# A change to a kernel

A Trainium2 kernel in raw Bass. Each change is traced through the code before it is run; then its result is given, and at the end why.

## The inputs

From the reference program:

~~~python
kernel_name = 'mk_gnn_ffn_d4_gnn_r8_af9ec4'
~~~

The reference program's inputs, by name, type and shape:

~~~text
x: float32 [384, 512]
src: int32 [6144]
dst: int32 [6144]
L0_gnn_Wv: float32 [512, 512]
L0_gnn_bv: float32 [512]
L0_gnn_Ww: float32 [1024, 1024]
L0_gnn_bw: float32 [1024]
L0_gnn_Wa: float32 [128, 1]
L0_gnn_ba: float32 [1]
L0_gnn_gamma: float32 [512]
L0_gnn_beta: float32 [512]
L1_gnn_W0: float32 [512, 512]
L1_gnn_b0: float32 [512]
L1_gnn_W1: float32 [512, 512]
L1_gnn_b1: float32 [512]
L1_gnn_W2: float32 [512, 512]
L1_gnn_b2: float32 [512]
L1_gnn_gn_weight: float32 [512]
L1_gnn_gn_bias: float32 [512]
L1_gnn_gn_mean_scale: float32 [512]
L1_ffn_w_up: float32 [256, 512]
L1_ffn_w_down: float32 [512, 256]
L2_gnn_W: float32 [512, 512]
L2_gnn_b: float32 [512]
L2_ffn_w_gating: float32 [512, 6]
L2_ffn_gamma: float32 [512]
L2_ffn_w1: float32 [6, 512, 256]
L2_ffn_w2: float32 [6, 256, 512]
L3_gnn_W_self: float32 [512, 512]
L3_gnn_W_neigh: float32 [512, 512]
L3_gnn_bias: float32 [512]
L3_gnn_gamma: float32 [512]
L3_gnn_beta: float32 [512]
L3_ffn_gate_w: float32 [64, 512]
L3_ffn_gate_b: float32 [64]
L3_ffn_w1: float32 [64, 512, 256]
L3_ffn_w3: float32 [64, 512, 256]
L3_ffn_w2: float32 [64, 256, 512]
~~~

## The kernel

This version passes the check below. Parts that the changes do not touch are left out, as marked.

~~~python
from contextlib import ExitStack
import concourse.bass as bass
from concourse import mybir
N = 384
D = 512
E = 6144
P = 128
NT = N // P
KD = D // P
ET = E // P
H = 8
HD = D // H
HW = 2 * HD
HV = HD + 1
F1 = 256
E2, F2 = 6, 256
E3, F3 = 64, 256
G3, TOPG, K3 = 8, 4, 8
ROUTED_SCALE = 2.5
LN_EPS = 1e-5
EPS = 1e-5
NEG = -3.0e38
NEG_FLOOR = -1.0e37
ROUND = 1.5 * 2.0 ** 23
SLOPE = 0.01
ROW = 2 * D + H
NGF = 15
# ... lines 28 to 35 stand in the diff
NWB, NWT = 11, 6
UPW, WROW = 2048, 3072
TOK = 512
CAP = 64
NOV = 8
OVER = 32
NTILE = E3 // 2 + NOV // 4
NOH = 4
NSM = 3
NXG = 4
f32 = mybir.dt.float32
bf16 = mybir.dt.bfloat16
f16 = mybir.dt.float16
f32r = mybir.dt.float32r
i32 = mybir.dt.int32
u32 = mybir.dt.uint32
SRC_PART = (slice(0, P * (NT - 1)), slice(P * (NT - 1), N))
NORMS = ("1", "3", "5", "6", "6b", "7", "8")
def nth(norm, tiles):
    return NT * NORMS.index(norm) + tiles
ALU = mybir.AluOpType
ACT = mybir.ActivationFunctionType
AX = mybir.AxisListType.X
def build(nc, a, out):
    ctx = ExitStack()
    with ctx:
        def sb(name, cols, dt=f32):
            return ctx.enter_context(nc.sbuf_tensor(name, [P, cols], dt))
        sems = {}
        def S(name):
            if name not in sems:
                sems[name] = ctx.enter_context(nc.semaphore(name))
            return sems[name]
        tab_src = nc.dram_tensor("tab_src", (N, ROW), f32, kind="Internal").ap()
        tab_dst = nc.dram_tensor("tab_dst", (N, ROW), f32, kind="Internal").ap()
        score = nc.dram_tensor("score", (N * N, H), f32, kind="Internal").ap()
        tok_tab = nc.dram_tensor("tok_tab", (TOK, D), f32, kind="Internal").ap()
        slot_tab = nc.dram_tensor("slot_tab", (N * E3, 4), i32, kind="Internal").ap()
        pick_out = nc.dram_tensor("pick_out", (N * K3, D), f32, kind="Internal").ap()
        with nc.sbuf_tensor("R1", [P, 18432], f32) as R1:
            pass
        sb("R1_before_spread", 17280)
        SPREAD = sb("R1_spread", NSM * N, f32r)
        with nc.sbuf_tensor("R2", [P, 18688], f32) as R2:
            pass
        sb("R2_before_results", 4608)
        RESULTS = sb("R2_results", 4 * D, f32r)
        sb("R2_after_results", 18688 - 4608 - 4 * D)
        WK = R1[:, 15360:18432]
        x_s = sb("x_s", NT * D)
        late = [sb(f"late{j}", n) for j, n in enumerate((3328, 3200, 3072))]
# ... lines 87 to 98 left out
        iota_h = sb("iota_h", N, f16)
        iota64 = sb("iota64", E3)
        fall48 = sb("fall48", 48)
        e_i = sb("e_i", 3 * ET, i32)
        e_f = sb("e_f", 4 * ET)
        e_h = sb("e_h", 2 * ET, f16)
        slot0 = sb("slot0", E3 * 4, i32)
        rest_rec = sb("rest_rec", 4, i32)
        most = sb("most", 1, i32)
        rec = sb("rec", NT * K3 * 4, i32)
        sm = sb("sm", 1536)
        smi = sb("smi", 32, u32)
        x3 = x_s[:, :].rearrange("p (t d) -> p t d", t=NT)
        xn3 = xn_s[:, :].rearrange("p (t d) -> p t d", t=NT)
        xT = xT_s[:, :].rearrange("p (k n) -> p k n", k=KD)
        cnt = cnt_s[:, :].rearrange("p (t n) -> p t n", t=NT)
        cntI = cntI_s[:, :].rearrange("p (t n) -> p t n", t=NT)
        src_i, dst_i, row_i = (e_i[:, j * ET:(j + 1) * ET] for j in range(3))
        src_f, dst_f, key_f, dup_f = (e_f[:, j * ET:(j + 1) * ET] for j in range(4))
        src_h, dst_h = e_h[:, 0:ET], e_h[:, ET:2 * ET]
        w_e3 = w_e[:, :].rearrange("p (t h) -> p t h", h=H)
        rec4 = rec[:, :].rearrange("p (t k c) -> p t k c", t=NT, k=K3)
        def r1(o, n, **kw):
            return R1[:, o:o + n]
        Ww = r1(0, 8192).rearrange("p (c n) -> p c n", c=8)
        Wv = r1(8192, 2048).rearrange("p (k n) -> p k n", k=KD)
        dup_s = R2[:, 1024:1536].bitcast(bf16)
        prod = [R2[:, 1536:2560], r1(ROW * NGD, 1024)]
        lsc = prod[0]
        ab = [R2[:, 2560 + ROW * j:2560 + ROW * j + ROW] for j in range(NT)] + [R2[:, 15384 + ROW * j:15384 + ROW * j + ROW] for j in range(NT)]
        oh_pe = R2[:, 5656:6040].bitcast(bf16).rearrange("p (s n) -> p s n", s=2)
        nodes_oh = r1(17464, 768).rearrange("p (s t e) -> p s t e", s=2, t=NT)
        ga = [r1(10240 + ROW * j, ROW) for j in range(7)] + [R2[:, 12288 + ROW * j:12288 + ROW * j + ROW] for j in range(3)]
        ga += [late[0][:, ROW * j:ROW * j + ROW] for j in range(3)] + [late[1][:, ROW * j:ROW * j + ROW] for j in range(2)]
        gd = [r1(ROW * j, ROW) for j in range(NGD)]
        mt = [r1(3072 * j, 3072).rearrange("p (n h) -> p n h", h=H) for j in range(NT)]
        mtf = [r1(3072 * j, 3072) for j in range(NT)]
        half_max = R2[:, 1024:2560]
        pT = [xT_s[:, 512 * j:512 * j + 512] for j in range(3)] + [r1(10240 + 512 * j, 512) for j in range(15)]
        wbuf = [r1(3072 * j, 3072) for j in range(5)] + [R2[:, 7680 + 3072 * j:10752 + 3072 * j] for j in range(3)] + [own[:, 0:3072] for own in late]
        w13 = [w[:, 0:2048].rearrange("p (k n) -> p k n", k=KD) for w in wbuf]
        w2e = [w[:, 2048:3072].rearrange("p (c n) -> p c n", c=2) for w in wbuf]
        L1W = R2[:, 0:6144].rearrange("p (l k n) -> p l k n", l=3, k=KD)
        F2W2 = R2[:, 0:6144].rearrange("p (e c n) -> p e c n", e=E2, c=2)
        F2W1 = R2[:, 6144:12288].rearrange("p (e k n) -> p e k n", e=E2, k=KD)
        L2W = R2[:, 12288:14336].rearrange("p (k n) -> p k n", k=KD)
        L3S = R2[:, 14336:16384].rearrange("p (k n) -> p k n", k=KD)
        L3N = R2[:, 16384:18432].rearrange("p (k n) -> p k n", k=KD)
        gateW = R2[:, 18432:18688].rearrange("p (k n) -> p k n", k=KD)
        B0 = 6144
        V = [R2[:, o:o + H * HV].rearrange("p (h c) -> p h c", c=HV) for o in (B0, B0 + H * HV, B0 + 5120)]
        wu = R2[:, B0 + 1536:B0 + 2560]
        wd = R2[:, B0 + 2560:B0 + 3584]
        bvr = R2[:, B0 + 3584:B0 + 4096]
        g0r = R2[:, B0 + 4096:B0 + 4608]
        b0r = R2[:, B0 + 4608:B0 + 5120]
# ... lines 155 to 160 stand in the diff
        ye = R2[:, 2560:4096].rearrange("p (t d) -> p t d", t=NT)
        yr = R2[:, 4096:5632].rearrange("p (t d) -> p t d", t=NT)
        xws = WK[:, 0:1536].rearrange("p (t d) -> p t d", t=NT)
        gT = WK[:, 1536:3072].rearrange("p (k n) -> p k n", k=KD)
        y6 = R2[:, 12288:13824].rearrange("p (t d) -> p t d", t=NT)
        ye7 = R2[:, 4096:5632].rearrange("p (t d) -> p t d", t=NT)
        hid = [WK[:, 768 * j:768 * j + 768].rearrange("p (c n) -> p c n", c=2) for j in range(2)]
        xg = [R2[:, D * j:D * j + D] for j in range(NXG)]
        xeT = [R2[:, 2048 + D * j:2048 + D * j + D].rearrange("p (k n) -> p k n", k=KD) for j in range(2)]
        act = [R2[:, 3072 + F3 * j:3072 + F3 * j + F3] for j in range(2)]
        hmid = [R2[:, 3584 + F3 * j:3584 + F3 * j + F3] for j in range(2)]
        hT = [R2[:, 4096 + F3 * j:4096 + F3 * j + F3].rearrange("p (c n) -> p c n", c=2) for j in range(2)]
        y_part = [[RESULTS[:, D * (2 * j + c):D * (2 * j + c) + D] for c in range(2)] for j in range(2)]
        spread = [SPREAD[:, N * j:N * j + N] for j in range(NSM)]
        rest_y, rest_oh = R2[:, 4608:5120], R2[:, 5120:5120 + N]
        slot_oh = [R2[:, 16896 + N // 2 * j:16896 + N // 2 * (j + 1)].bitcast(bf16).rearrange("p (t n) -> p t n", t=NT) for j in range(NOH)]
        first_oh = xg[0][:, 0:N].rearrange("p (t n) -> p t n", t=NT)
        b2r, b3r, g3r, be3r = (rows[:, D * j:D * j + D] for j in range(4))
        bcol = [cols[:, KD * j:KD * j + KD] for j in range(7)]
        xq = WK[:, 0:768].bitcast(bf16).rearrange("p (t d) -> p t d", t=NT)
        xqT = WK[:, 768:1536].bitcast(bf16).rearrange("p (k n) -> p k n", k=KD)
        hb = WK[:, 1536:2304].rearrange("p (t f) -> p t f", t=NT)
        hq = WK[:, 2304:2688].bitcast(bf16).rearrange("p (t f) -> p t f", t=NT)
        hqT = WK[:, 2688:3072].bitcast(bf16).rearrange("p (c n) -> p c n", c=2)
        hr, hd = (xT_s[:, 768 * j:768 * j + 768].rearrange("p (t f) -> p t f", t=NT) for j in range(2))
        wuq = wq[:, 0:1024].rearrange("p (k n) -> p k n", k=KD)
        wdq = wq[:, 1024:2048].rearrange("p (c n) -> p c n", c=2)
        wg_s = sb("wg_s", KD * E2)
        wg = wg_s[:, :].rearrange("p (k n) -> p k n", k=KD)
        iota_m = sb("iota_m", N, f16)
        tok_w = sb("tok_w", NT * E3 * 4, bf16)
        tok_w4 = tok_w[:, :].rearrange("p (t e c) -> p t e c", t=NT, e=E3)
        over_tw = sb("over_tw", NT * NOV * 4, bf16)
        over_tw4 = over_tw[:, :].rearrange("p (t e c) -> p t e c", t=NT, e=NOV)
        slot_tok = sb("slot_tok", NTILE, i32)
        slot_f = sb("slot_f", 2 * NTILE)
        place1_s = sb("place1", NT * E3)
        place1 = place1_s[:, :].rearrange("p (t e) -> p t e", t=NT)
        over_place = sb("over_place", NT * NOV)
        over_place3 = over_place[:, :].rearrange("p (t e) -> p t e", t=NT)
        over_id = sb("over_id", NOV, i32)
        load_s = sb("load_s", E3)
        tri8 = sb("tri8", G3 * G3)
        te = "p (t e) -> p t e"
        scores8, biased, masked, replaced, selw, place = (
            WK[:, o:o + NT * E3].rearrange(te, t=NT) for o in (0, 192, 704, 896, 1088, 1280))
        top_in_group = WK[:, 384:576].rearrange("p (g m) -> p g m", m=8)
        beats, ties = WK[:, 1952:2144], WK[:, 2144:2336]
# ... lines 209 to 216 left out
            return e // 2 if e < E3 else E3 // 2 + (e - E3) // 4
        def parts(i):
            if i < E3 // 2:
                return [(2 * i + h, slice(CAP * h, CAP * h + CAP)) for h in range(2)]
            return [(E3 + 4 * (i - E3 // 2) + q, slice(OVER * q, OVER * q + OVER)) for q in range(4)]
        def taken_over(i):
            return [e for e in range(NWB, E3 + NOV) if tile_of(e - NWB) == i]
        def loaded(i):
            return 16 * sum(len(parts(j)) for j in range(i % NWT, i + 1, NWT))
        small = {}
        used = [0]
        def V_(name, n):
            if name not in small:
                small[name] = sm[:, used[0]:used[0] + n]
                used[0] += n
                assert used[0] <= 1536
            return small[name]
        xin, srcd, dstd = a["x"], a["src"], a["dst"]
        tiles = "(t p) d -> p t d"
        chunks = "(k p) n -> p k n"
        def rest(eng, one_expert, before=None, after=None):
            eng.wait_ge(S("over_ready"), 2)
            fullest = eng.value_load(most[0:1, 0:1], min_val=0, max_val=N)
            with eng.If(fullest > CAP):
                if before is not None:
                    before()
                for s in range(NT):
                    with eng.Fori(0, E3) as e:
                        one_expert(eng, s, e, e + (E3 * s + 1))
                if after is not None:
                    after()
        block = ctx.enter_context(nc.Block())
        @block.sync
        def _(sp):
            ww = a["L0_Ww"].rearrange("(c p) n -> p c n", p=P)
            sp.dma_start(x3[:, 0], xin[0:P, :]).then_inc(S("x_loaded0"), 16)
            sp.dma_start(Ww[:, 0:4, 0:D], ww[:, 0:4, 0:D]).then_inc(S("Ww_loaded_src0"), 16)
            sp.dma_start(x3[:, 1:NT], xin[P:N, :].rearrange(tiles, p=P)).then_inc(S("x_loaded1"), 16)
            sp.dma_start(Ww[:, 0:4, D:2 * D], ww[:, 0:4, D:2 * D]).then_inc(S("Ww_loaded_src1"), 16)
            sp.dma_start(src_i, srcd.rearrange("(p t) -> p t", p=P)).then_inc(S("edges_loaded"), 16)
            sp.dma_start(dst_i, dstd.rearrange("(p t) -> p t", p=P)).then_inc(S("edges_loaded"), 16)
            for row, name in ((war, "L0_Wa"), (bar, "L0_ba")):
                sp.dma_start(row, a[name].partition_broadcast(P)).then_inc(S("rows0_loaded"), 16)
            sp.dma_start(Ww[:, 4:8, :], ww[:, 4:8, :]).then_inc(S("Ww_loaded_dst"), 16)
            sp.dma_start(bwr, a["L0_bw"].partition_broadcast(P)).then_inc(S("Ww_loaded_dst"), 16)
            for t in range(NT):
                sp.wait_ge(S("src_rows_ready"), 2 * t + 2)
                sp.dma_start(tab_src[P * t:P * t + P, :], ab[t]).then_inc(S("src_rows_stored"), 16)
            for t in range(NT):
                sp.wait_ge(S("dst_rows_ready"), 2 * t + 2)
                sp.dma_start(tab_dst[P * t:P * t + P, :], ab[NT + t]).then_inc(S("dst_rows_stored"), 16)
            sp.wait_ge(S("rows_added"), 3)
            sp.dma_start(Wv, a["L0_Wv"].rearrange(chunks, p=P)).then_inc(S("value_bit_loaded"), 16)
            for row, name in ((bvr, "L0_bv"), (g0r, "L0_gamma"), (b0r, "L0_beta")):
                sp.dma_start(row, a[name].partition_broadcast(P)).then_inc(S("value_bit_loaded"), 16)
            sp.dma_start(wu.rearrange("p (k n) -> p k n", k=KD), a["L1_wu"].rearrange(chunks, p=P)).then_inc(S("value_bit_loaded"), 16)
            sp.dma_start(wd.rearrange("p (k n) -> p k n", k=2), a["L1_wd"].rearrange(chunks, p=P)).then_inc(S("value_bit_loaded"), 16)
            sp.wait_ge(S("consts_ready"), 1)
            spare = tok_tab[0:2 * P, :].rearrange("(p c) (j d) -> p c j d", c=2, d=P)[:, 1]
            sp.dma_start(spare, ident[:, None, :].to_broadcast([P, D // P, P])).then_inc(S("tokens_stored"), 16)
            sp.wait_ge(S("no_token_ready"), 5)
            slots = slot_tab.rearrange("(s p e) c -> s p (e c)", s=NT, p=P)
            for q in range(NT):
                sp.dma_start(slots[q], slot0[:, :]).then_inc(S("slots_filled"), 16)
            sp.wait_ge(S("V_ready"), NT)
            for j in range(2):
                sp.wait_ge(S(f"scores_stored{j}"), 8 * ET)
            own = score[0:N * P, :].rearrange("(p n) h -> p n h", p=P)
            sp.dma_start(mt[0][:, 0:N // 2], own[:, 0:N // 2]).then_inc(S("half_back"), 16)
            sp.dma_start(mt[0][:, N // 2:N], own[:, N // 2:N]).then_inc(S("read_back0"), 16)
            for i in range(1, NT):
                sp.dma_start(mt[i], score[N * P * i:N * P * (i + 1), :].rearrange("(p n) h -> p n h", p=P)).then_inc(S(f"read_back{i}"), 16)
            for j, name in enumerate(("L2_b", "L3_bias", "L3_gamma", "L3_beta")):
                sp.dma_start(rows[:, D * j:D * j + D], a[name].partition_broadcast(P)).then_inc(S("rows_loaded"), 16)
            sp.dma_start(gateb[:, :], a["L3_gate_b"].partition_broadcast(P)).then_inc(S("rows_loaded"), 16)
            sp.dma_start(wg, a["L2_w_gating"].rearrange(chunks, p=P)).then_inc(S("weights_loaded"), 16)
            sp.dma_start(cols[:, :], a["fcols"]).then_inc(S("rows_loaded"), 16)
            sp.dma_start(L2W, a["L2_W"].rearrange(chunks, p=P)).then_inc(S("weights_loaded"), 16)
            sp.dma_start(L3S, a["L3_self"].rearrange(chunks, p=P)).then_inc(S("weights_loaded"), 16)
            sp.dma_start(L3N, a["L3_neigh"].rearrange(chunks, p=P)).then_inc(S("weights_loaded"), 16)
            sp.dma_start(gateW, a["L3_gate_w"].rearrange(chunks, p=P)).then_inc(S("weights_loaded"), 16)
            sp.wait_ge(S("x_ready"), NT * 0 + NT)
            for l in range(3):
                sp.dma_start(L1W[:, l], a[f"L1_W{l}"].rearrange(chunks, p=P)).then_inc(S(f"L1W{l}_loaded"), 16)
            def load_up(e, rows_):
                sp.dma_start(wbuf[e % NWB][:, 0:UPW], rows_[:, 0:UPW]).then_inc(S(f"up_w{tile_of(e) % NWT}"), 16)
            def load_down(e, rows_):
                sp.dma_start(wbuf[e % NWB][:, UPW:WROW], rows_[:, UPW:WROW]).then_inc(S(f"down_w{tile_of(e) % NWT}"), 16)
            def load_expert(e):
                load_up(e, a["L3_w"][e])
                load_down(e, a["L3_w"][e])
            for e in range(5):
                load_expert(e)
            sp.wait_ge(S("wq_ready"), 2)
            sp.dma_start(F2W1, a["L2_w1"].rearrange("e (k p) n -> p e k n", p=P)).then_inc(S("F2W_loaded"), 16)
            sp.wait_ge(S("h_out_psum"), NT)
            sp.dma_start(F2W2, a["L2_w2"].rearrange("e (c p) n -> p e c n", p=P)).then_inc(S("F2W_loaded"), 16)
            sp.wait_ge(S("neighT_ready"), KD)
            load_expert(8)
            for t in range(NT):
                sp.wait_ge(S("xn_ready"), nth("8", t + 1))
                own = tok_tab[0:2 * P, :].rearrange("(p c) d -> p c d", c=2)[:, 0, :] if t == 0 else tok_tab[P + P * t:2 * P + P * t, :]
                sp.dma_start(own, xn3[:, t]).then_inc(S("tokens_stored"), 16)
            sp.wait_ge(S("x_ready"), NT * 7)
# ... lines 321 to 349 left out
        def _(pool):
# ... lines 351 to 366 left out
            step(pool.iota(iota_h[:, :], pattern=[[1, N]], base=0, channel_multiplier=0, **imprecise))
# ... lines 368 to 374 left out
            for c, value in enumerate((TOK, N * K3, 0, 0)):
# ... lines 376 to 395 left out
            def gather_src(u):
                j, t = u % NGF, BY_DMA[u]
                if u == NGF - 1:
                    pool.wait_ge(S("score_filled"), 16 * 9)
                if u >= NGF:
                    pool.wait_ge(S("rows_added"), BY_DMA[u - NGD] + 1)
                pool.indirect_dma_start(out=ga[j], out_offset=None, in_=tab_src[:, :],
                                        in_offset=bass.IndirectOffsetOnAxis(ap=src_i[:, t:t + 1], axis=0)).then_inc(S("first_src_rows") if u < NEARLY else S("next_src_rows") if u < NGF else S(f"edge_rows{u % NGD}"), 16)
            def gather_dst(u):
                j, t = u % NGD, BY_DMA[u]
                if u >= NGD:
                    pool.wait_ge(S("rows_added"), BY_DMA[u - NGD] + 1)
# ... lines 408 to 424 left out
            for u in range(NDMA):
                if scattered <= BY_DMA[u] - 4:
# ... lines 427 to 432 left out
                while scattered <= BY_DMA[u] - 3:
                    scatter_score(scattered)
                    scattered += 1
            while scattered < ET:
# ... lines 437 to 479 left out
        def _(pe):
# ... lines 481 to 505 left out
            for t in range(NT):
                pe.wait_ge(S("xT_ready"), nth("1", t + 1))
                for half in range(2):
                    if t:
                        pe.wait_ge(S("src_half_ready"), 2 * (t - 1) + half + 1)
                    else:
                        pe.wait_ge(S(f"Ww_loaded_src{half}"), 16)
                    project(t, 3 + half, xT, Ww[:, 0:4, D * half:D * half + D]).then_inc(S("src_rows_psum"), 1)
                    if t == 0:
                        transposes("1", half + 1).then_inc(S("xT_psum"), 1)
                    if t == 1:
                        if half == 0:
                            pe.wait_ge(S("edge_idx_ready"), 1)
                        keys(half)
            pe.wait_ge(S("Ww_loaded_dst"), 32)
            for t in range(NT):
                for half in range(2):
                    if t:
                        pe.wait_ge(S("dst_half_ready"), 2 * (t - 1) + half + 1)
                    project(t, (5, 0)[half], xT, Ww[:, 4:8, D * half:D * half + D]).then_inc(S("dst_rows_psum"), 1)
            for g in range(DUP_TABLE, DUP_EARLY):
                keys(g)
            pe.wait_ge(S("src_rows_ready"), 2 * NT)
            pe.wait_ge(S("dst_rows_ready"), 2 * NT)
            def turn_onehots(t):
                i = BY_PE.index(t)
                pe.wait_ge(S("pe_onehot_ready"), i + 1)
                if i:
                    pe.wait_ge(S("w_ready"), BY_PE[i - 1] + 1)
                for b in range(2):
                    for s in range(NT):
                        last = pe.transpose(pbh[5][:, P * (NT * b + s):P * (NT * b + s) + P], oh_pe[:, b, P * s:P * s + P], identb[:, :])
                last.then_inc(S("pe_onehot_turned"), 1)
            def take_rows(t, share):
                i = BY_PE.index(t)
                if share == 0:
                    pe.wait_ge(S("nodes_onehot"), i + 1)
                    if i:
                        pe.wait_ge(S("prod_ready"), BY_PE[i - 1] + 1)
                    if 1 <= i <= NT:
                        pe.wait_ge(S("V_ready"), i)
                b, s = share // NT, share % NT
                own = nodes_oh[:, b, s, :]
                for half in range(2):
                    last = pe.matmul(pb[3 + half][:, :], own, ab[share][:, D * half:D * half + D], start=(share == 0), stop=(share == 2 * NT - 1))
                last = pe.matmul(pb[5][:, 400:400 + H], own, ab[share][:, 2 * D:ROW], start=(share == 0), stop=(share == 2 * NT - 1), skip_group_check=True)
                if share == 2 * NT - 1:
                    last.then_inc(S("edge_rows_psum"), 1)
            def project_v(v):
                pe.wait_ge(S("value_bit_loaded"), 96)
                pe.wait_ge(S("prod_ready"), BY_PE[v] + 1)
# ... lines 557 to 570 stand in the diff
                if ahead:
                    if ahead[0] - e == LEAD:
                        turn_onehots(ahead[0])
                    for share in SHARES.get(ahead[0] - e, ()):
                        take_rows(ahead[0], share)
                elif e // 8 in range(1, 1 + NT):
                    project_v(e // 8 - 1)
            pe.wait_ge(S("cnt_ready"), NT)
            pe.wait_ge(S("dup_used"), 2 * (ET // 4) - 1)
            for t in range(NT):
                for s in range(NT):
                    pe.matmul(pb[6][:, t:t + 1], cnt[:, s, P * t:P * t + P], ones[:, 0:1], start=(s == 0), stop=(s == NT - 1))
            for s in range(NT):
                pe.matmul(pb[7][:, 0:N], ones[:, :], cnt[:, s, :], start=(s == 0), stop=(s == NT - 1))
            pe.wait_ge(S("cnt_ready"), 2 * NT + 2)
            pe.matmul(pb[6][:, 8:10], ones[:, :], V_("wabs", 2), start=True, stop=True).then_inc(S("deg_neigh_psum"), 1)
            keep_busy(5, 18)
            pe.wait_ge(S("V_ready"), NT)
            def transpose_scores(i, c):
                pe.wait_ge(S("shifted_ready"), NT * i + c + 1)
                for half in range(2):
                    u = 2 * (NT * i + c) + half
                    if u >= 2:
                        pe.wait_ge(S("probs_ready"), u - 1)
                    for j in range(4):
                        last = pe.transpose(pb[u % 2][:, P * j:P * j + P], mt[i][:, P * c:P * c + P, 4 * half + j], ident[:, :])
                    last.then_inc(S("scoresT_psum"), 1)
            def attend(i, c):
                pe.wait_ge(S("probs_ready"), 2 * (NT * i + c) + 2)
                if i == NT - 1 and c == 0:
                    pe.wait_ge(S("half_sc_ready"), 1)
                for h in range(H):
                    last = pe.matmul(pb[2 + 2 * i + h // 4][:, HV * (h % 4):HV * (h % 4) + HV], pT[2 * (NT * i + c) + h // 4][:, P * (h % 4):P * (h % 4) + P],
                                     V[c][:, h, :], start=(c == 0 and h % 4 == 0), stop=(c == NT - 1), skip_group_check=True)
                if c == NT - 1:
                    last.then_inc(S("attended_psum"), 1)
            for u in range(NT * NT):
                transpose_scores(u // NT, u % NT)
                if u:
                    attend((u - 1) // NT, (u - 1) % NT)
            attend(NT - 1, NT - 1)
            pe.wait_ge(S("shifter_added"), NT)
            keep_busy(7, 14)
            for t in range(NT):
                transposes("3", t).then_inc(S("xT_psum"), 1)
            for l in range(3):
                pe.wait_ge(S(f"L1W{l}_loaded"), 16)
                if l == 0:
# ... lines 619 to 635 left out
            for t in range(NT):
                for k in range(KD):
                    pe.matmul(pb[3 + t][:, P * k:P * k + P], ident[:, :], x3[:, t, P * k:P * k + P], start=(k == 0), stop=False, skip_group_check=True)
            for k in range(KD):
                pe.wait_ge(S("hT_ready"), 2 * KD + k + 1)
                for t in range(NT):
                    last = pe.matmul(pb[3 + t][:, P * k:P * k + P], xT[:, k, P * t:P * t + P], ident[:, :], start=False, stop=True, skip_group_check=True)
# ... lines 643 to 771 left out
            def find_slots(i):
# ... lines 773 to 778 left out
                for e, part in parts(i):
                    for t in range(NT):
                        own = tok_w4[:, t, e, :] if e < E3 else over_tw4[:, t, e - E3, :]
                        last = pe.matmul(pb[6][part, o:o + 4], slot_oh[i % NOH][:, t, part], own, start=(t == 0), stop=(t == NT - 1), tile_position=(0, part.start))
# ... lines 783 to 829 left out
            def combine_last():
                i = NTILE - 1
                pe.wait_ge(S("spread_ready"), NTILE)
                for c, part in enumerate(("y_high_ready", "y_low_ready")):
                    pe.wait_ge(S(part), NTILE)
                    for t in range(NT):
                        last = pe.matmul(pb[t][:, :], spread[i % NSM][:, P * t:P * t + P], y_part[i % 2][c], start=False, stop=(c == 1), skip_group_check=True)
                        if c == 1:
                            last.then_inc(S("combined"), 1)
            def combine(i):
                pe.wait_ge(S("spread_ready"), i + 1)
                pe.wait_ge(S("y_low_ready"), i + 1)
                for t in range(NT):
                    for c in range(2):
                        last = pe.matmul(pb[t][:, :], spread[i % NSM][:, P * t:P * t + P], y_part[i % 2][c], start=(i == 0 and c == 0), stop=False, skip_group_check=True)
# ... lines 845 to 877 left out
            def multiply_rest(pe, s, e, nth_):
# ... lines 879 to 895 left out
                for t in range(NT):
                    last = pe.matmul(pb[t][:, :], rest_oh[:, P * t:P * t + P], rest_y, start=False, stop=True, skip_group_check=True)
# ... lines 898 to 900 left out
        def _(act_):
# ... lines 902 to 905 left out
            def roots(*values):
                rooted[0] += 1
                act_.wait_ge(S("root_asked"), rooted[0])
                for n_, (o, v, plus) in enumerate(values):
# ... lines 910 to 924 left out
            for t in range(NT):
                for half in range(2):
                    act_.wait_ge(S("src_rows_psum"), 2 * t + half + 1)
                    act_.activation(ab[t][:, D * half:D * half + D], pb[3 + half][:, :], ACT.Copy).then_inc(S("src_half_ready"), 1)
                    if t == 0:
                        copy_T("1", half + 1)
# ... lines 931 to 933 left out
            for t in range(ET - 1):
                if t + LEAD in BY_PE:
                    turn_back(BY_PE.index(t + LEAD))
                act_.wait_ge(S("prod_ready"), t + 1)
                for h in range(H):
                    own = prod[t % 2][:, P * h:P * h + P]
                    act_.activation(own, own, ACT.Copy, accum_out=w_e3[:, t, h:h + 1]).then_inc(S("heads_summed"), 1)
            act_.wait_ge(S("onehot_used"), ET)
            act_.wait_ge(S("w_ready"), ET)
# ... lines 943 to 947 left out
            for j, w in enumerate((wu, wd)):
# ... lines 949 to 1085 left out
        def _(dve):
            issued = [0]
            def go(ins):
                issued[0] += 1
                return ins.then_inc(S("dve_step"), 1)
# ... lines 1091 to 1139 left out
                        if norm is None:
                            go(ins)
                        else:
                            ins.then_inc(S("xn_ready"), 1)
                if norm is None:
                    settle()
                else:
                    dve.wait_ge(S("xn_ready"), nth(norm, NT))
            def tile_root(y, t):
                one(dve.bn_stats(st[:, t, :], y))
                aggregate(t)
                dve.wait_ge(S("root_asked"), asked[0])
            def tile_norm(dst, src, t):
                dve.wait_ge(S("root_ready"), asked[0])
                one(dve.reciprocal(rstd[:, t:t + 1], rstd[:, t:t + 1]))
                ts(dst[:, t, :], src[:, t, :], mv[:, t, 0:1], rstd[:, t:t + 1], ALU.subtract, ALU.mult).then_inc(S("xn_ready"), 1)
            for t in range(NT):
                dve.wait_ge(S(f"x_loaded{min(t, 1)}"), 16)
                tile_root(x3[:, t, :], t)
                tile_norm(xn3, x3, t)
            dve.wait_ge(S("xn_ready"), nth("1", NT))
            dve.wait_ge(S("edges_loaded"), 32)
            go(dve.tensor_copy(src_f, src_i))
            go(dve.tensor_copy(dst_f, dst_i))
            go(dve.tensor_copy(src_h, src_i))
            go(dve.tensor_copy(dst_h, dst_i))
            settle()
            one(stt(key_f, src_f, float(N), dst_f, ALU.mult, ALU.add))
            dve.wait_ge(S("consts_ready"), 1)
            go(ts(ident16[:, 0:P], ident[:, :], float(N), None, ALU.mult))
            dve.tensor_copy(ident16[:, P:2 * P], ident[:, :]).then_inc(S("dve_step"), 1)
            issued[0] += 1
            settle()
            dve.engine_nop().then_inc(S("edge_idx_ready"), 1)
            dve.wait_ge(S("rows0_loaded"), 32)
            waL, waR = V_("waL", P), V_("waR", P)
            go(ts(waL, war, SLOPE, None, ALU.mult))
            go(ts(waR, war, 1.0 - SLOPE, None, ALU.mult))
            settle()
            heads = "p (h c) -> p h c"
            waL3 = bc(waL[:, None, :], [P, H // 2, P])
            def linear_part(row, half, ready, bias=None):
                own, o = lsc[:, D * half:D * half + D].rearrange(heads, h=H // 2), 2 * D + H // 2 * half
                share = row[:, o:o + H // 2]
                one(tt(own, row[:, D * half:D * half + D].rearrange(heads, h=H // 2), waL3, ALU.mult))
                if bias is None:
                    ins = dve.tensor_reduce(share, own, AX, ALU.add)
                else:
# ... lines 1188 to 1193 stand in the diff
                dve.wait_ge(S("key_psum"), g + 1)
                keys = pb[6 + g % 2]
                if g:
                    stt(dup_scr[:, P:2 * P], pb[7 - g % 2][:, 3 * P:4 * P], key_f[:, t:t + 1], ones,
                        ALU.is_equal, ALU.mult, accum_out=dup0_f[:, g:g + 1]).then_inc(S("dup_used"), 1)
                for j in range(4):
                    e = t + j
                    lo = P * (j - 1) if j else 0
                    go(stt(dup_scr[:, 256 * j:256 * j + P * (j + 1) - lo], keys[:, lo:P * (j + 1)], key_f[:, e:e + 1],
                           before_s[:, 0:2 * P] if j else tri, ALU.is_equal, ALU.mult, accum_out=dup_f[:, e:e + 1]))
                if g:
                    dve.wait_ge(S("dup_used"), 2 * g)
                    settle()
                    go(tt(dup_f[:, t:t + 1], dup_f[:, t:t + 1], dup0_f[:, g:g + 1], ALU.add))
                settle()
                stt(row_i[:, t:t + 4], dup_f[:, t:t + 4], 262144.0, key_f[:, t:t + 4], ALU.mult, ALU.add).then_inc(S("dup_used"), 1)
                dve.wait_ge(S("dup_used"), 2 * g + 1)
            for t in range(NT):
# ... lines 1212 to 1217 stand in the diff
                dve.wait_ge(S("Ww_loaded_dst"), 32)
                for half in range(2):
                    dve.wait_ge(S("dst_rows_psum"), 2 * t + half + 1)
# ... lines 1221 to 1226 stand in the diff
                dve.wait_ge(S("rows_added"), t + 1)
                dve.wait_ge(S("prod_ready"), t + 1)
                one(dve.tensor_reduce(w_e3[:, t, :], prod[t % 2].rearrange(heads, h=H), AX, ALU.add))
            def add_linear(t):
# ... lines 1231 to 1250 stand in the diff
                    seek_duplicates(t // 4)
                if t % 8 == 1 and 1 <= t // 8 < 1 + NT:
                    v = t // 8 - 1
                    dve.wait_ge(S("value_bit_loaded"), 96)
                    dve.wait_ge(S("V_psum"), v + 1)
                    go(dve.tensor_copy(V[v][:, :, HD], ones[:, 0:H]))
                    tt(V[v][:, :, 0:HD], pb[4][:, :].rearrange(heads, h=H), bvr.rearrange(heads, h=H), ALU.add).then_inc(S("V_ready"), 1)
                if t >= 2:
                    dve.wait_ge(S("heads_summed"), H * (t - 1))
                waR3 = bc(waR[:, None, :], [P, H, P])
                if t >= 2:
                    add_linear(t - 2)
                if t in BY_PE:
                    dve.wait_ge(S("edge_rows_psum"), BY_PE.index(t) + 1)
                    for half, ready in enumerate(("rows_added", "prod_ready")):
                        stt(prod[t % 2][:, D * half:D * half + D].rearrange(heads, h=H // 2), pb[3 + half][:, :].rearrange(heads, h=H // 2), 0.0,
                            waR3[:, 0:H // 2], ALU.max, ALU.mult).then_inc(S(ready), 1)
                else:
                    u = BY_DMA.index(t)
                    j = u % NGF
                    if u == 0:
                        dve.wait_ge(S("first_src_rows"), 16 * NEARLY)
                    if u == NEARLY:
                        dve.wait_ge(S("next_src_rows"), 16 * (NGF - NEARLY))
                    dve.wait_ge(S(f"edge_rows{u % NGD}"), 16 * sum(1 if e < NGF else 2 for e in range(u % NGD, u + 1, NGD)))
                    tt(ga[j], ga[j], gd[u % NGD], ALU.add).then_inc(S("rows_added"), 1)
                    dve.wait_ge(S("rows_added"), t + 1)
                    stt(prod[t % 2].rearrange(heads, h=H), ga[j][:, 0:2 * D].rearrange(heads, h=H), 0.0, waR3,
                        ALU.max, ALU.mult).then_inc(S("prod_ready"), 1)
            sum_heads(ET - 1)
            add_linear(ET - 2)
            add_linear(ET - 1)
            outdeg = V_("outdeg", 3)
            dve.wait_ge(S("value_bit_loaded"), 96)
            for t in range(NT):
                go(tt(x3[:, t, :], x3[:, t, :], b0r, ALU.add))
            dve.wait_ge(S("cnt_ready"), 2 * NT)
            for s in range(NT):
                go(tt(cntI[:, s, P * s:P * s + P], cntI[:, s, P * s:P * s + P], ident[:, :], ALU.add))
            nmax = V_("nmax", 24)
            dis, dinv, wsc, half_sc = V_("dis", 3), V_("dinv", 3), V_("wsc", 2), V_("half_sc", 4)
            def row_max(i):
                m = nmax[:, H * i:H * i + H]
                if i == 0:
                    dve.wait_ge(S("half_back"), 16)
                    one(tt(half_max[:, 0:768], mtf[i][:, 0:768], mtf[i][:, 768:1536], ALU.max))
                    one(tt(half_max[:, 0:384], half_max[:, 0:384], half_max[:, 384:768], ALU.max))
                    dve.wait_ge(S("read_back0"), 16)
# ... lines 1299 to 1327 left out
            def take_attended(t):
                dve.wait_ge(S("attended_psum"), t + 1)
                own = [pb[2 + 2 * t + j][:, 0:4 * HV].rearrange("p (h c) -> p h c", c=HV) for j in range(2)]
                for j in range(2):
                    go(ts(rs[:, H * t + 4 * j:H * t + 4 * j + 4], own[j][:, :, HD], 1e-30, None, ALU.max))
                settle()
                one(dve.reciprocal(rs[:, H * t:H * t + H], rs[:, H * t:H * t + H]))
                for j in range(2):
                    go(tt(y0[:, t, 256 * j:256 * j + 256].rearrange("p (h c) -> p h c", c=HD), own[j][:, :, 0:HD],
# ... lines 1337 to 1359 left out
            first = V_("first", 144).rearrange("p (t c) -> p t c", t=NT)
# ... lines 1361 to 1363 left out
            go(stt(first, xn3[:, :, 64:112], 0.5, bc(fall48[:, None, :], [P, NT, 48]), ALU.is_gt, ALU.mult))
# ... lines 1365 to 1369 left out
            go(dve.tensor_reduce(far, V_("first", 144).rearrange("p (c i) -> p c i", i=16), AX, ALU.max))
# ... lines 1371 to 1409 left out
            ones2 = first[:, :, 0:32].rearrange("p t (c i) -> p t c i", i=16)
            one(tt(ones2, bc(iota64[:, None, None, 0:16], [P, NT, 2, 16]), bc(nibs[:, :, :, None], [P, NT, 2, 16]), ALU.is_equal))
            go(tt(first[:, :, 0:32], first[:, :, 0:32], bc(amp[:, :, None], [P, NT, 32]), ALU.mult))
            settle()
            dve.wait_ge(S("shifter_added"), NT)
            tt(x3[:, :, 128:160], x3[:, :, 128:160], first[:, :, 0:32], ALU.add).then_inc(S("x_ready"), NT)
# ... lines 1416 to 1530 left out
            for t in range(NT):
# ... lines 1532 to 1541 left out
                one(ts(gm6[:, 8 * t:8 * t + 8], iota64[:, 0:8], idx[:, t:t + 1], den6[:, t:t + 1], ALU.is_equal, ALU.mult))
# ... lines 1543 to 1586 left out
            other, own = bc(g3[:, :, None, :], [P, NT, G3, G3]), bc(g3[:, :, :, None], [P, NT, G3, G3])
            be, ti = (v.rearrange("p (t g m) -> p t g m", t=NT, g=G3) for v in (beats, ties))
            go(tt(be, other, own, ALU.is_gt))
            one(tt(ti, other, own, ALU.is_equal))
# ... lines 1591 to 1610 left out
            def onehots(i):
                if i >= NOH:
                    dve.wait_ge(S("slots_psum"), i - NOH + 1)
                for e, part in parts(i):
                    for t in range(NT):
                        if e < E3:
                            ts(slot_oh[i % NOH][:, t, part], iota_h[:, 1:CAP + 1], place1[:, t, e:e + 1], None, ALU.is_equal).then_inc(S("slot_onehot"), 1)
                        else:
                            ts(slot_oh[i % NOH][:, t, part], iota_h[:, CAP + 1:CAP + OVER + 1], over_place3[:, t, e - E3:e - E3 + 1], None, ALU.is_equal).then_inc(S("slot_onehot"), 1)
# ... lines 1620 to 1635 left out
            def spread_slots(i):
# ... lines 1637 to 1639 left out
                ts(spread[i % NSM], iota_m[:, :], slot_f[:, 2 * i:2 * i + 1], None, ALU.is_equal).then_inc(S("spread_ready"), 1)
# ... lines 1641 to 1644 left out
            scr8 = R2[:, 17664:17664 + NOV * E3].rearrange("p (j e) -> p j e", j=NOV)
            mine = R2[:, 17664 + NOV * E3:17664 + 2 * NOV * E3].rearrange("p (j e) -> p j e", j=NOV)
# ... lines 1647 to 1656 left out
            def choose_overfull():
                one(tt(mine, bc(rank_b[:, None, :], [P, NOV, E3]), bc(iota64[:, 0:NOV, None], [P, NOV, E3]), ALU.is_equal))
# ... lines 1659 to 1684 left out
            for e, part in parts(0):
                for t in range(NT):
                    ts(first_oh[:, t, part], iota_h[:, 1:CAP + 1], place1[:, t, e:e + 1], None, ALU.is_equal).then_inc(S("first_onehot"), 1)
# ... lines 1688 to 1736 left out
            def find_picks():
# ... lines 1738 to 1749 left out
                for t in range(NT):
                    for k in range(K3):
                        c = K3 * t + k
                        go(stt(scr8[:, k, :], iota64[:, :], idx8f[:, c:c + 1], place[:, t, :], ALU.is_equal, ALU.mult, accum_out=pick_row_f[:, c:c + 1]))
                        go(stt(mine[:, k, :], iota64[:, :], idx8f[:, c:c + 1], selw[:, t, :], ALU.is_equal, ALU.mult, accum_out=recf[:, t, k, 2:3]))
# ... lines 1755 to 1757 left out
            def gate_rest(dve, s, e, nth_):
# ... lines 1759 to 1763 left out
                ts(rest_oh, iota_m[:, :], rest_code, rest_rec[:, 2:3].bitcast(f32), ALU.is_equal, ALU.mult).then_inc(S("rest_spread"), 1)
# ... lines 1765 to 1802 left out
~~~

## The check

Each version is built for the chip and then run in the instruction-level simulator with its race detector on. The run must end, and the outputs must be finite and agree with the reference within bounds. A version can fail by a data race, a semaphore race, a deadlock, NaN or inf, wrong values, a read of memory that it has not written, or a refusal by the build. The simulator fills memory that was never written with NaN and refuses most reads of bytes that still belong to an earlier tile.

## Change 1, to the kernel above

~~~diff
--- before.py
+++ after.py
@@ -28,8 +28,11 @@
 NEARLY = 13
 BY_PE = tuple(range(7, ET, 8))
 BY_DMA = tuple(t for t in range(ET) if t not in BY_PE)
+COUNTED_EARLY = BY_DMA[:12]
 NDMA = len(BY_DMA)
 LEAD = 6
+def counted(e):
+    return len(COUNTED_EARLY) + sum(t not in COUNTED_EARLY for t in range(e + 1))
 SHARES = {5: (0,), 4: (1, 2), 3: (3,), 2: (4, 5)}
 DUP_TABLE, DUP_EARLY = 2, 7
 NGD = 6
@@ -155,6 +158,7 @@
         bwr = R2[:, B0 + 5120:B0 + 6144]
         oh = R2[:, 0:768].bitcast(bf16).rearrange("p (b s n) -> p b s n", b=2, s=2)
         abs_scr = [R2[:, 2560 + 512 * j:3072 + 512 * j].bitcast(bf16) for j in range(2)]
+        early_oh = [R2[:, 6144 + 384 * k:6528 + 384 * k].bitcast(bf16).rearrange("p (s n) -> p s n", s=2) for k in range(len(COUNTED_EARLY))]
         war = R2[:, 768:896]
         bar = R2[:, 896:897]
         y0 = R2[:, 1024:2560].rearrange("p (t d) -> p t d", t=NT)
@@ -557,14 +561,19 @@
                 project(v, 4, xT, Wv).then_inc(S("V_psum"), 1)
             pe.wait_ge(S("src_half_ready"), 2 * NT)
             pe.wait_ge(S("dst_half_ready"), 2 * NT)
-            for e in range(ET):
-                own = oh_pe if e in BY_PE else oh[:, e % 2]
-                if e not in BY_PE:
-                    pe.wait_ge(S("onehot_ready"), e + 1)
+            def count_edges(own, first, last_one):
                 for s in range(NT):
                     last = pe.matmul(pb[s][:, 0:N], own[:, 0, P * s:P * s + P], own[:, 1, :],
-                                     start=(e == 0), stop=(e == ET - 1), skip_group_check=True)
+                                     start=first, stop=last_one, skip_group_check=True)
                 last.then_inc(S("onehot_used"), 1)
+            for k, own in enumerate(early_oh):
+                pe.wait_ge(S("onehot_ready"), k + 1)
+                count_edges(own, k == 0, False)
+            for e in range(ET):
+                if e not in COUNTED_EARLY:
+                    if e not in BY_PE:
+                        pe.wait_ge(S("onehot_ready"), counted(e))
+                    count_edges(oh_pe if e in BY_PE else oh[:, e % 2], False, e == ET - 1)
                 if e % 4 == 3 and DUP_EARLY <= (e + 1) // 4 < ET // 4:
                     keys((e + 1) // 4)
                 ahead = [t for t in BY_PE if 0 <= t - e <= LEAD]
@@ -1188,6 +1197,11 @@
                     one(dve.tensor_reduce(share, own, AX, ALU.add))
                     ins = ts(share, share, bias, None, ALU.add)
                 ins.then_inc(ready, 1)
+            def onehots_for(o, t, ready):
+                go(ts(o[:, 0, :], iota_h[:, :], src_f[:, t:t + 1], None, ALU.is_equal))
+                ts(o[:, 1, :], iota_h[:, :], dst_f[:, t:t + 1], None, ALU.is_equal).then_inc(ready, 1)
+            def early_onehots(k):
+                onehots_for(early_oh[k], COUNTED_EARLY[k], S("onehot_ready"))
             dup_scr, dup0_f = dup_s, V_("dup0_f", ET // 4)
             def seek_duplicates(g):
                 t = 4 * g
@@ -1212,6 +1226,7 @@
                 for half in range(2):
                     dve.wait_ge(S("src_half_ready"), 2 * t + half + 1)
                     linear_part(ab[t], half, S("src_rows_ready"))
+                    early_onehots(2 * t + half)
                     if t == 1:
                         seek_duplicates(half)
             for t in range(NT):
@@ -1221,6 +1236,7 @@
                     tt(ab[NT + t][:, D * half:D * half + D], pb[(5, 0)[half]][:, :], bwr[:, D * half:D * half + D], ALU.add).then_inc(S("dst_half_ready"), 1)
                     dve.wait_ge(S("dst_half_ready"), 2 * t + half + 1)
                     linear_part(ab[NT + t], half, S("dst_rows_ready"), bar)
+                    early_onehots(2 * (NT + t) + half)
             for g in range(DUP_TABLE, DUP_EARLY):
                 seek_duplicates(g)
             def sum_heads(t):
@@ -1231,20 +1247,16 @@
                 dve.wait_ge(S("heads_summed"), H * min(t + 1, ET - 1))
                 share = pb[5][:, 400:400 + H] if t in BY_PE else ga[BY_DMA.index(t) % NGF][:, 2 * D:ROW]
                 tt(w_e3[:, t, :], w_e3[:, t, :], share, ALU.add).then_inc(S("w_ready"), 1)
-            def onehots_for(o, t, ready):
-                go(ts(o[:, 0, :], iota_h[:, :], src_f[:, t:t + 1], None, ALU.is_equal))
-                ts(o[:, 1, :], iota_h[:, :], dst_f[:, t:t + 1], None, ALU.is_equal).then_inc(ready, 1)
             for t in range(ET):
-                if t >= 2:
-                    dve.wait_ge(S("onehot_used"), t - 1)
                 if t in BY_PE:
                     dve.engine_nop().then_inc(S("onehot_ready"), 1)
-                else:
+                elif t not in COUNTED_EARLY:
+                    dve.wait_ge(S("onehot_used"), counted(t - 2))
                     onehots_for(oh[:, t % 2], t, S("onehot_ready"))
                 if t + LEAD in BY_PE:
                     i = BY_PE.index(t + LEAD)
                     if i:
-                        dve.wait_ge(S("onehot_used"), BY_PE[i - 1] + 1)
+                        dve.wait_ge(S("onehot_used"), counted(BY_PE[i - 1]))
                     onehots_for(oh_pe, t + LEAD, S("pe_onehot_ready"))
                 settle()
                 if t % 4 == 0 and t // 4 >= DUP_EARLY:
~~~

### Trace

1. The diff, hunk by hunk.
 - Constants: `COUNTED_EARLY = BY_DMA[:12]`. `BY_PE` is 7,15,23,31,39,47, so the early edge tiles are 0..6 and 8..12. `counted(e)` is 12 plus the number of non-early tiles up to e.
 - `early_oh`: twelve bf16 views of R2, 384 words each, at 6144+384k, covering 6144..10752.
 - PE: `count_edges` on banks `pb[0..2]`. Twelve early calls run first, then the loop over the 36 other tiles. It waits on `onehot_ready` and increments `onehot_used`.
 - DVE: `onehots_for` moves up and `early_onehots(k)` is added.
 - DVE src loop: k = 0..5. DVE dst loop: k = 6..11.
 - DVE main loop: the wait `onehot_used >= t - 1` for t >= 2 goes. Non-early, non-PE tiles wait for `counted(t - 2)`, and the `oh_pe` reuse waits for `counted(BY_PE[i - 1])`.

2. Semaphore counts. DVE increments `onehot_ready` 12 times early. At t=7 the nop makes 13, t=13 makes 14, t=14 makes 15, t=15 (nop) makes 16. PE waits k+1 = 1..12 early. At e=13 it waits `counted(13)` = 12 + {7,13} = 14, which matches t=13. At e=14 it waits 15, which matches. At e=46 it waits 12 + 35 = 47, and DVE has made 12 + 35 = 47 after t=46. `onehot_used` totals 12 + 36 = 48, so ACT's `wait_ge(S("onehot_used"), ET)` is met only by the last one.

3. Reuse of `oh`. At t=13 the wait is `counted(11)` = 13, slot 1, first use. At t=16 it is `counted(14)` = 15, so tile 14 (slot 0) has been read. At t=17 it is `counted(15)` = 16, and tile 13 in slot 1 was read at count 14. Matmuls complete in program order, so the count stands for every earlier one. Slots are safe.

4. Reuse of `oh_pe`. At t=9 (t+LEAD=15), DVE waits `counted(7)` = 13, which PE's e=7 call supplies. The transposes of `oh_pe` for tile 7 are at e=1, before it on PE. At t=41 the wait is `counted(39)` = 12 + 28 = 40, and tile 39 is the 28th non-early tile (40 tiles in 0..39 less 12). Correct.

5. Could PE and DVE block each other? Early PE calls need only one-hots that DVE writes in the src and dst loops, and the last DVE dst step needs `dst_rows_psum` 6, issued earlier on PE. DVE's `seek_duplicates(2..6)` needs `key_psum`, from `keys(g)` issued before the early counts. At e=8 PE runs `project_v(0)`, which waits `prod_ready` 8. DVE reaches it at t=7, whose `edge_rows_psum` comes from shares taken at e=2..5. At t=9 DVE needs `V_psum` 1 from e=8. At e=9 PE waits `w_ready` 8, which `add_linear(7)` gives at t=9 after the V step. No cycle in the printed lines.

6. PSUM. `start=first` is true only for k=0, once in each of banks 0, 1, 2, and all later calls accumulate. DVE's last read of `pb[0]` is covered by PE's wait `dst_half_ready >= 2 * NT`, which precedes the early calls. Stop falls at e=47, a tile outside `COUNTED_EARLY`. The sum order changes but holds small integers in fp32.

7. Operands. `iota_h` is now read earlier. The printed DVE wait that precedes both the old and the new read is `consts_ready` 1. Between the old and new places the visible waits are on PE, ACT and DMA loads. The Pool lines that increment `consts_ready` are left out, so nothing is concluded. `src_f` and `dst_f` are settled before the loops. Forms and dtypes equal those of the earlier `oh` writes.

8. Who else owns R2 6144..10752? With B0 = 6144: V[0] is 6144..6664, V[1] is 6664..7184, `wu` 7680..8704, `wd` 8704..9728, `bvr` 9728..10240, `g0r` 10240..10752. `bwr` starts at 11264 and `ab[2]` ends at 5656, both clear. `early_oh[4]` starts at 7680, so k=4..11 lie exactly under `wu`, `wd`, `bvr` and `g0r`.

9. V[0] and V[1] against k=0..2. DVE writes V[0] at t=9 after `V_psum` 1, incremented by `project_v(0)` at e=8, behind all early matmuls on PE. Ordered.

10. `wu`, `wd`, `bvr`, `g0r` are DMA writes. SP's gate is `sp.wait_ge(S("rows_added"), 3)`, followed by the loads. Does rows_added = 3 imply that PE has finished reading `early_oh[4..11]`? The third increment is DVE's `tt(ga[j], ...)` at t=2. DVE waits up to there are:
 - t=0: no `onehot_used` wait (tile early), `first_src_rows`, `edge_rows0`.
 - t=1: `onehots_for(oh_pe, 7, ...)` with i=0, so no wait; `edge_rows1`.
 - t=2: `heads_summed >= 8`, and `add_linear(0)` also asks 8; `edge_rows2`.
 None is an `onehot_used` wait.

11. Could ACT carry the order? `heads_summed` 8 comes from ACT at t=0, after `prod_ready` 1. `turn_back(0)` runs at ACT's t=1 (1+6=7) and presumably depends on PE's `turn_onehots(7)` at e=1, behind the early counts. But it precedes only the heads of t=1, that is `heads_summed` 16, which DVE first asks for at t=3. That is one trip too late, since rows_added 3 is already out at t=2.

12. Could the gathers carry it? They need the tables, stored by SP after `src_rows_ready` and `dst_rows_ready`. PE waits on those same values before its early counts, so both branches fork from there. The dst gathers reuse R1 0..6192 under `Ww`, which needs only the dst projections. DVE's `seek_duplicates(6)` needs `keys(6)`, issued before the early matmuls. Other Pool and ACT waits in lines 408-424 and 931-933 are left out; no printed line links them to `onehot_used`.

13. So the SP DMAs into R2 7680..10752 and the PE reads of `early_oh[4..11]` have no semaphore path between them. Before the change no one-hots lay there, so `rows_added` 3 needed no such link. Time alone may keep them apart (36 short matmuls against store, gather and three adds), but that is not an order; engines synchronise only through semaphores, as the Trainium skill's architecture page states. If the DMA won, the counts would be garbage as well.

14. Weighing: counts, slot reuse, PSUM and progress all close. The overlap of the early one-hots with the value-bit loads stays open on every printed path, and the race detector should meet it before any output comparison. Forecast: a data race between the SP loads of `bvr`/`g0r`/`wu`/`wd` and the PE reads of `early_oh`.

Verdict before the run: it fails with a data race (chance of passing: 14 in 100).

### Result

The version failed with a data race.

~~~text
RaceCondition: Single-core race (core 0)
WRITE(R2) without proper synchronization with prior op READ(R2) which is PE instruction #153, but this WRITE is only synchronized with PE instructions through #123. The current op is SDMA packets on HWDGE queue of SP (qSPDynamicHW) engines 0,1,2,3,4,5,6,7,8,9,10,11,12,13,14,15 (#17 on engine 0).
Prior Instruction I-1687 :  PE Matmult out=[dt.float32@bank2_set:[[512, 128], [1, 384]]] in=[dt.bfloat16@R2_set+19584:[[37376, 128], [1, 384]], dt.bfloat16@R2_set+19456:[[37376, 128], [1, 128]]] start_tensor_calc=False stop_tensor_calc=False tile_size=(128, 128) tile_position=(0, 0)  update:S[onehot_used]++1
Current Instruction I-76 :  SP DMACopy out=[dt.float32@R2_set+9728:[[18688, 128], [1, 512]]] in=[dt.float32@L0_bv_set:[[0, 128], [1, 512]]] queue=qSPDynamicHW mode=Copy oob_is_err=True cce_op=AluOpType.bypass single_packet=False ant_dge_precooked=True  update:S[value_bit_loaded]+=16
~~~

## Trying a fix

Steps 10 and 13 found this. SP instruction I-76 loads `L0_bv` into `bvr`, R2 9728; PE instruction #153 reads `early_oh[9]` at byte 19456 of its bf16 view, word 9728, while SP is ordered only through PE #123. SP needs the twelfth `onehot_used`, which also covers `g0r`, `wu` and `wd`.

~~~diff
--- before.py
+++ after.py
@@ -272,4 +272,5 @@
             sp.wait_ge(S("rows_added"), 3)
             sp.dma_start(Wv, a["L0_Wv"].rearrange(chunks, p=P)).then_inc(S("value_bit_loaded"), 16)
+            sp.wait_ge(S("onehot_used"), len(COUNTED_EARLY))
             for row, name in ((bvr, "L0_bv"), (g0r, "L0_gamma"), (b0r, "L0_beta")):
                 sp.dma_start(row, a[name].partition_broadcast(P)).then_inc(S("value_bit_loaded"), 16)
~~~

The twelfth increment comes from the last early matmul group, so every read of `early_oh` precedes all four kinds of load. Those groups need no value-bit load, and PE first waits for `value_bit_loaded` at e=8, after them, so no cycle arises. `Wv` lies in R1 and stays ahead of the wait. The remaining risk is an order in left-out lines that rested on the removed early waits of DVE; the printed ones close. Chance of passing: 87 in 100.

The patched version passed the check.

The run confirms that the wait closes the race and that no second fault shows; the patched version was not run on a chip. It cures the fault, giving up the overlap of the four kinds of load with the early counts, while `Wv` stays ahead. The load of `b0r`, whose words 10752..11264 lie clear of `early_oh`, and the later SP instructions wait as well. By the printed lines, a DVE wait for the same count before the third `rows_added` would also serve; it was not run. "at byte 19456" is false: the offset counts bf16 elements, which gives word 9728.

## Why change 1 failed

Engines run independently and are ordered only through semaphores, as the Trainium skill's architecture page states. Before the change no one-hots lay in these words, so `rows_added` 3 sufficed. The twelfth `onehot_used` covers all early reads because, by the skill's TensorE page, matmuls complete in program order. A chip has the same unordered overlap: a late PE could read weight, bias or gamma bits as one-hots.

The trace in hindsight. The forecast was right: step 8 found the overlay, and steps 10 and 13 decided the case; they hold. Step 11 guessed that `turn_back(0)` depends on PE ("presumably"), and step 12 left the hidden Pool and ACT waits open. The message does not test the guess, but it shows that no hidden wait supplied the missing order. Step 7 left `iota_h` open because the Pool lines are not printed; the patched version keeps that early read and raised nothing. The passes of steps 3 to 6 and 9, on slot reuse, progress, PSUM and the V writes, agree with the patched version.

To carry over. When a change places new buffers in words that a later DMA or another engine overwrites, check that the overwrite is ordered, directly or through other semaphores, after the last read of those buffers on every engine that reads them, not just after progress on the engine that wrote them.
